# A change to a kernel

A Trainium2 kernel in raw Bass. Each change is traced through the code before it is run; then its result is given, and at the end why.

## The inputs

The reference program's inputs, by name, type and shape:

~~~text
x: float32 [625, 1024]
src: int32 [20625]
dst: int32 [20625]
edge_type_8: int32 [20625]
L0_gnn_weight: float32 [8, 1024, 1024]
L0_gnn_root: float32 [1024, 1024]
L0_gnn_bias: float32 [1024]
L0_gnn_w_gate: float32 [2048, 1024]
L0_gnn_b_gate: float32 [1024]
L0_ffn_weight_int8: int8 [1024, 1024]
L0_ffn_weight_scale: float32 [1024, 1]
L0_ffn_bias: float32 [1024]
L1_gnn_W: float32 [1024, 1024]
L1_gnn_b: float32 [1024]
L1_ffn_router_w: float32 [1024, 8]
L1_ffn_w1: float32 [8, 1024, 256]
L1_ffn_b1: float32 [8, 256]
L1_ffn_w2: float32 [8, 256, 1024]
L1_ffn_b2: float32 [8, 1024]
L1_ffn_sw1: float32 [1024, 256]
L1_ffn_sb1: float32 [256]
L1_ffn_sw2: float32 [256, 1024]
L1_ffn_sb2: float32 [1024]
~~~

## The kernel

This version passes the check below. Parts that the changes do not touch are left out, as marked.

~~~python
from contextlib import ExitStack
import numpy as np
import concourse.bass as bass
from concourse import mybir
F32 = mybir.dt.float32
F32R = mybir.dt.float32r
BF16 = mybir.dt.bfloat16
I32 = mybir.dt.int32
I8 = mybir.dt.int8
ALU = mybir.AluOpType
ACT = mybir.ActivationFunctionType
AX = mybir.AxisListType.X
N, D, R, E = 625, 1024, 8, 20625
P, C = 125, 5
NPAD = 626
# ... lines 16 to 24 left out
CAP = 196
HC = CAP // 2
# ... lines 27 to 31 left out
K2 = 73
# ... lines 33 to 41 left out
    def up(self, *events):
        self.n += self.step
        for ev in events:
            self.value_of[ev] = (self.sem, self.n)
        return self.sem, self.step
# ... lines 47 to 49 left out
    def wait_ge(self, sem, value):
        if self.had.get(id(sem), 0) < value:
            self.had[id(sem)] = value
            self.e.wait_ge(sem, value)
# ... lines 54 to 62 left out
class Banks:
# ... lines 64 to 66 left out
        self.turn, self.held, self.freed, self.of = 0, {}, [()] * NB, {}
    def take(self, name, *freed):
        while self.turn % NB in self.held.values():
            self.turn += 1
        b = self.turn % NB
        self.turn += 1
        self.held[name] = self.of[name] = b
        old = self.freed[b]
        self.freed[b] = freed or old
        return b, old
    def drop(self, *names):
        for name in names:
            del self.held[name]
def gnn_ffn_kernel(nc, x, src, dst, typ, w_root, w_rel, w_gate, w_gnn, w_e1, w_e2, w_s1, w_s2, w_int8,
# ... lines 81 to 89 left out
    with ExitStack() as ctx:
        def sb(name, shape, dt, where=ctx):
            return where.enter_context(nc.sbuf_tensor(name, shape, dt))
        phx = ExitStack()
# ... lines 94 to 105 stand in the diff
        sb("holex", [128, 2 * C * D - 16 * NPAD], F32)
        Uw = sb("U", [128, C, D], F32)
        stage = sb("stage", [128, 2, SW], F32)
# ... lines 109 to 112 left out
        Atot = sb("Atot", [P, C, N], F32, phx)
        phx.close()
        AT = sb("AT", [P, C, N], F32R)
# ... lines 116 to 118 left out
        ident = sb("ident", [128, 128], F32)
# ... lines 120 to 128 left out
        deg = sb("deg", [P, 4, C], F32)
# ... lines 130 to 136 left out
        rwh = sb("rwh", [128, 8, 8], F32R)
        rwl = sb("rwl", [128, 8, 8], F32R)
        b1s = sb("b1s", [128, 9, 2], F32)
        W8a = sb("W8a", [128, 4, D // 4], I32)
        ps = ctx.enter_context(nc.psum_tensor("ps", [128, NB, 512], F32))
# ... lines 142 to 168 left out
        ph0.close()
        ph3 = ExitStack()
        uTh = sb("uTh", [128, 8, NPAD], F32R, ph3)
        uTl = sb("uTl", [128, 8, NPAD], F32R, ph3)
        sb("hole3", [P, 2 * C * D - 16 * NPAD], F32, ph3)
# ... lines 174 to 213 stand in the diff
        value_of, counts, known = {}, [], []
        def count(name, step=1):
            counts.append(Count(ctx.enter_context(nc.semaphore(name)), value_of, step))
            return counts[-1]
        def at(*event):
            return value_of[event] if known else value_of.get(event, (None, 0))
        product = count("products_done")
        a_hi, v_lo, p_lo = count("act_high_parts"), count("dve_low_parts"), count("pool_low_parts")
        a_row, v_row, p_row = count("act_done"), count("dve_done"), count("pool_done")
        a_out, v_out = count("act_evicted"), count("dve_evicted")
# ... lines 224 to 246 left out
        banks = Banks()
# ... lines 248 to 273 left out
        for n in range(8):
            if n < 6:
                group(w_e1[n + 1], 128, *[("e1", n + 1, t) for t in range(4)])
            group(w_e2[n], 128, *[("e2", n, t // 2, t % 2) for t in range(4)])
            if n == 6:
# ... lines 279 to 285 stand in the diff
        def high_parts(e, on, to, split):
            for i in range(split[0], min(to, len(tiles))):
                if tiles[i][0] is None:
                    continue
                s, h, _ = places(i)
# ... lines 291 to 300 left out
                    e.tensor_tensor(l, s, h.bitcast(F32), ALU.subtract).then_inc(*own.up(("lo", i)))
# ... lines 302 to 309 left out
        x_stat = lambda k, c: (xTh[:, k, c * P:(c + 1) * P], xTl[:, k, c * P:(c + 1) * P])
        u_stat = lambda k, c: (uTh[:, k, c * P:(c + 1) * P], uTl[:, k, c * P:(c + 1) * P])
# ... lines 312 to 317 left out
        whole, rest = whole_[:, 0:C, 0:N], rest_[:, 0:C, 0:N]
        part_of = lambda t, i, j: t[:, i, j * P:(j + 1) * P]
        pairs = [(i, j) for i in range(C) for j in range(i)]
        swaps = lambda c: [(i, j) for a, b in pairs[2 * c:2 * c + 2] for i, j in ((a, b), (b, a))] + [(c, c)]
# ... lines 322 to 335 left out
        def sync(e, on):
# ... lines 337 to 344 left out
                if name[0] == "gate" and g <= tiles[tile["gate", 0, 4]][0]:
# ... lines 346 to 349 left out
            first = lambda *name: tiles[tile[name]][0]
# ... lines 351 to 426 left out
        def tensor(e, on):
            def turn(name, c, source, *ready):
# ... lines 429 to 438 left out
            def three(b, i, stats, first, last):
                rows = tiles[i][2]
                mh, ml = rh[0:rows, i % RT, :], rl[0:rows, i % RT, :]
                sh, sl = stats
                parts = [(sh, mh), (sh, ml)] + ([(sl, mh)] if sl is not None else [])
                for n, (a, m) in enumerate(parts):
                    ins = e.matmul(ps[0:P, b, :], a, m, start=first and n == 0, stop=last and n == len(parts) - 1)
                return ins
            def by_tile(name, first, K, stat, freed, ready=(), also=None):
                took = [banks.take((*name, c), freed(c)) for c in range(C)]
                for k in range(K):
                    for c, (b, old) in enumerate(took):
# ... lines 451 to 453 left out
                        ins = three(b, first + k, stat(k, c), k == 0, k == K - 1)
                        if k == K - 1:
                            ins.then_inc(*product.up((*name, c), *([("used", first + k)] if c == C - 1 else [])))
                        elif c == C - 1:
                            ins.then_inc(*product.up(("used", first + k)))
# ... lines 459 to 468 stand in the diff
                        ins = three(b, first + k, stat(k, c), k == 0, k == K - 1)
                        if k == K - 1:
                            ins.then_inc(*product.up((*name, c), *([("used", first + k)] if c == C - 1 else [])))
                        elif c == C - 1:
                            ins.then_inc(*product.up(("used", first + k)))
                        if k == K // 2:
                            middle(c)
                    between(c)
            def end_chunks(name):
                banks.drop(*[(*name, c) for c in range(C)])
            nothing = lambda c: None
# ... lines 480 to 490 left out
            for unit in range(R + 2):
                for hf in range(2):
                    freed = lambda c, unit=unit, hf=hf: ("u" if unit == 0 else "he", unit, c, hf) if unit else ("u", 0, c, hf)
                    first = unit_tile(unit, hf, 0)
# ... lines 495 to 530 left out
            took = [banks.take(("many", i)) for i in range(7)]
            on.wait_ge(*at("flag"))
            with e.If(e.value_load(many[0:1, 0:1])):
                many_products(e, Waiter(e), [ev for _, freed in took for ev in freed])
            banks.drop(*[("many", i) for i in range(7)])
            by_chunk(("spread", R - 1, 1), tile["h", R - 1, 1, 0], C, a_stat(R - 1), lambda c: ("u", R, c, 1), lambda c: (("adj", R - 1),),
                     lambda c: u_turn(c - 1) if c else None, nothing)
            end_chunks(("spread", R - 1, 1))
# ... lines 539 to 546 stand in the diff
                on.wait_ge(*at(*ev))
            e.transpose(ps[0:1, b, 0:P], qs[:, 0:1], ident[0:P, 0:P]).then_inc(*product.up(("q max turned",)))
            banks.drop(("q max",))
            b, freed = banks.take(("q all",), ("q scale",))
# ... lines 551 to 555 left out
            def quantised(c):
                b, freed = banks.take(("q", c), ("q turned", c))
                pb = ps[:, b, :].bitcast(BF16)
                on.wait_ge(*at("q", c))
                on.wait_ge(*at("identb"))
                for ev in freed:
                    on.wait_ge(*at(*ev))
                for k in range(8):
                    ins = e.transpose(pb[:, k * 128:k * 128 + P], xq[:, c, k * 128:(k + 1) * 128], identb[0:P, 0:P])
                ins.then_inc(*product.up(("q turn", c)))
                banks.drop(("q", c))
            quantised(0)
            quantised(1)
            for c in range(C):
                if c + 2 < C:
                    quantised(c + 2)
# ... lines 572 to 578 stand in the diff
                    for k in range(8):
                        ins = e.matmul(ps[0:P, b, :], xqT[:, k, c * P:(c + 1) * P], Wb[:, k, HALF[hf]], start=k == 0, stop=k == 7)
                    ins.then_inc(*product.up(("ffn", c, hf)))
# ... lines 582 to 601 stand in the diff
            with e.If(e.value_load(many[0:1, 0:1])):
                rest_products(e, Waiter(e), [ev for _, freed in took for ev in freed])
            banks.drop(*[("rest", c) for c in range(C + 2)])
# ... lines 605 to 619 left out
            def logits(v):
                v0, vn = HV[v]
                b, freed = banks.take(("logits", v), ("logits", v, "out"))
                on.wait_ge(*at("n4", "lo", (2, 4)[v], 1))
                on.wait_ge(*at("router low"))
# ... lines 625 to 631 stand in the diff
            def expert_in(n, halves, i0, th, tl, ready, freed, closes, also=None):
                took = {(f, v): banks.take(("in", n, f, v), freed(f, v)) for f in range(2) for v in halves}
                for t4 in range(4):
                    mh, ml = rh[:, (i0 + t4) % RT, :], rl[:, (i0 + t4) % RT, :]
                    for (f, v), (b, old) in took.items():
                        v0, vn = HV[v] if n == 8 else (0, CAP)
                        on.wait_ge(*at("lo", i0 + t4))
                        for ev in (*ready, *old):
                            on.wait_ge(*at(*ev))
                        for kk in range(2):
                            k = 2 * t4 + kk
                            ws = slice(kk * 256 + f * 128, kk * 256 + (f + 1) * 128)
                            for j, (a, m) in enumerate(((mh, th), (mh, tl), (ml, th))):
                                ins = e.matmul(ps[:, b, 0:vn], a[:, ws], m[:, k, v0:v0 + vn], start=k == 0 and j == 0, stop=k == 7 and j == 2)
                        done = [("used", i0 + t4)] if closes and f == 1 else []
                        ins.then_inc(*product.up(("in", n, f, v, t4), *done))
                    if also:
                        also(t4)
                banks.drop(*[("in", n, f, v) for f, v in took])
            def expert_turn(n):
                for j in range(2):
                    q, _ = xe_row(n, j)
# ... lines 654 to 665 left out
            def routed_out(n):
                freed = (lambda j, hf: ("own low", j, hf)) if n == 7 else (lambda j, hf: ("eo", n, j, hf))
                took = {(j, hf): banks.take(("out", n, j, hf), freed(j, hf)) for hf in range(2) for j in range(2)}
                for hf in range(2):
                    for k in range(2):
                        i = tile["e2", n, hf, k]
                        mh, ml = rh[:, i % RT, :], rl[:, i % RT, :]
                        for j in range(2):
                            b, old = took[j, hf]
# ... lines 675 to 706 left out
            def ranks(t4):
                if t4 == 2:
# ... lines 709 to 711 left out
                    on.wait_ge(*at("triu"))
                    for ev in freed:
                        on.wait_ge(*at(*ev))
# ... lines 715 to 721 stand in the diff
            for hf in range(2):
                by_tile(("shared", hf), tile["s2", hf, 0], 2, hs_stat, lambda c: ("y shared", c, hf), (("hl", 8, 1, 0), ("hl", 8, 1, 1)))
            pair = [banks.take(("comb", v), ("cT half", v)) for v in range(2)]
            on.wait_ge(*at("comb low"))
# ... lines 726 to 819 left out
        def scalar(e, on):
            split = [0]
            highs = lambda to: high_parts(e, on, to, split)
            def root(name, c):
# ... lines 824 to 826 left out
            def norm(name, c, *ready):
# ... lines 828 to 830 left out
                e.activation(U[:, c, :], X[:, c, :], ACT.Identity, bias=sm[:, 2, c:c + 1], scale=sm[:, 3, c:c + 1]).then_inc(*a_row.up((name, "norm", c)))
            def turned(name, c, th, *over):
                for q in range(2):
                    b = banks.of[name, "turn", c, q]
                    on.wait_ge(*at(name, "turned", c, q))
                    for ev in over:
# ... lines 837 to 844 stand in the diff
            def key_rows(g):
                on.wait_ge(*at("keys out"))
# ... lines 847 to 849 left out
            def adjacency_copy(r):
# ... lines 851 to 857 left out
                    on.wait_ge(*at("spread", r - 2, 1, C - 1))
                    on.wait_ge(*at("sources summed", r - 2))
# ... lines 860 to 866 stand in the diff
            root("n1", 1)
            highs(8)
# ... lines 869 to 908 left out
            for hf in range(2):
                for c in range(C):
                    on.wait_ge(*at("he", R + 1, c, hf))
                    on.wait_ge(*at("unit", R + 1, 1, C - 1))
                    e.copy(ZX[:, c, HALF[hf]], zx_place(c, hf)).then_inc(*a_row.up(("zx copied", hf)))
            for r in range(R):
                if r + 1 < R:
                    adjacency_copy(r + 1)
                if 3 <= r <= 7:
                    c = r - 3
# ... lines 919 to 924 stand in the diff
                turned("un", c - 1, uTh, *over_u)
            highs(tile["gate", 0, 0] + RT)
            on.wait_ge(*at("small"))
            e.copy(rwh[:], rw[:]).then_inc(*a_row.up(("router high",)))
            turned("un", C - 1, uTh, *over_u)
            for c in range(C):
                on.wait_ge(*at("un", "turned", c, 1))
                e.activation(U[:, c, :], U[:, c, :], ACT.Tanh).then_inc(*a_row.up(("tanh", c)))
            for c in range(C):
                on.wait_ge(*at("spread", R - 1, 1, C - 1))
# ... lines 935 to 963 stand in the diff
            def g_high(c, hf):
                on.wait_ge(*at("g", c, hf))
# ... lines 966 to 980 stand in the diff
                if c < C - 1:
                    norm("n4", c, ("g low", c, 0), ("g low", c, 1))
# ... lines 983 to 1008 left out
            def routed_out(n):
# ... lines 1010 to 1019 left out
                for j in range(2):
                    m = 2 * n + j
                    for hf in range(2):
                        on.wait_ge(*at("out", n, j, hf, 1))
                        on.wait_ge(*at("gnn end"))
                        on.wait_ge(*at("b2 low"))
                        if m >= 3:
# ... lines 1027 to 1034 stand in the diff
            on.wait_ge(*at("centred"))
            e.activation(ga[2][:], ga[1][:], ACT.Exp).then_inc(*a_row.up(("exp",)))
            highs(S1 + RT)
            silu(8, 0, hsm, ("gnn end",))
            silu(8, 1, hsm, ("gnn end",))
            highs(S1 + RT + 4)
            on.wait_ge(*at("comb turned"))
# ... lines 1042 to 1061 left out
        def vector(e, on):
            split = [0]
            lows = lambda to: low_parts(e, on, to, split, v_lo)
# ... lines 1065 to 1089 left out
            def turned(name, c, th, tl):
                for q in range(2):
                    b = banks.of[name, "turn", c, q]
                    h, l = (t[:, 4 * q:4 * q + 4, c * P:(c + 1) * P] for t in (th, tl))
                    on.wait_ge(*at(name, "hi", c, q))
                    e.tensor_tensor(l, ps[:, b, 0:4 * P].rearrange("p (k n) -> p k n", k=4), h.bitcast(F32), ALU.subtract).then_inc(
                        *v_out.up((name, "lo", c, q)))
# ... lines 1097 to 1214 left out
            def add_total(r):
# ... lines 1216 to 1218 left out
                    on.wait_ge(*at("total", r - 1))
                e.tensor_tensor(Atot[:].rearrange("p c i -> p (c i)"), acb[0][0:P, :] if r == 1 else Atot[:].rearrange("p c i -> p (c i)"), acb[r % 2][0:P, :],
# ... lines 1221 to 1226 stand in the diff
                    on.wait_ge(*at("counts summed"))
                    e.tensor_reduce(qs[:, 4:5], sm[:, 5, :], AX, ALU.max).then_inc(*v_row.up(("most of each",)))
                    on.wait_ge(*at("most turned"))
                    e.tensor_reduce(qs[0:1, 5:6], ps[0:1, banks.of["most",], 0:P], AX, ALU.max).then_inc(*v_out.up(("most",)))
# ... lines 1231 to 1243 left out
            def inverse_degrees():
                on.wait_ge(*at("degree root"))
                e.reciprocal(deg[:, 2, :], deg[:, 1, :]).then_inc(*v_row.up(("inverse",)))
                on.wait_ge(*at("inverse"))
                e.tensor_tensor(deg[:, 1, :], deg[:, 2, :], deg[:, 2, :], ALU.mult).then_inc(*v_row.up(("inverse 1",)))
                on.wait_ge(*at("inverse 1"))
                e.tensor_tensor(deg[:, 1, :], deg[:, 1, :], deg[:, 0, :], ALU.mult).then_inc(*v_row.up(("inverse 2",)))
                on.wait_ge(*at("inverse 2"))
# ... lines 1252 to 1257 stand in the diff
            lows(tile["gate", 0, 5])
            for c in range(C):
# ... lines 1260 to 1262 left out
                e.scalar_tensor_tensor(out=U[:, c, HALF[1]], in0=ps[0:P, banks.of["spread", R - 1, 1, c], :], scalar=rc[:, R - 1, c:c + 1],
                                       in1=U[:, c, HALF[1]], op0=ALU.mult, op1=ALU.add).then_inc(*v_out.up(("u", R, c, 1)))
                if c:
                    turned("un", c - 1, uTh, uTl)
            lows(tile["gate", 0, 0] + RT)
# ... lines 1268 to 1270 left out
            for c in range(C):
                on.wait_ge(*at("tanh", c))
                on.wait_ge(*at("xn", c))
                e.tensor_tensor(U[:, c, :], U[:, c, :], XL[:, c, :], ALU.subtract).then_inc(*v_row.up(("gap", c)))
            for c in range(C):
                on.wait_ge(*at("gate", 0, c))
                on.wait_ge(*at("zx copied", 0))
                e.tensor_tensor(ZX[:, c, HALF[0]], ps[0:P, banks.of["gate", 0, c], :], ZX[:, c, HALF[0]], ALU.add).then_inc(*v_out.up(("z", 0, c)))
                on.wait_ge(*at("z", 0, c))
# ... lines 1280 to 1287 stand in the diff
            stats("n2", 0, 0, X, ("x1", 0, 0))
            stats("n2", 1, 0, X, ("x1", 1, 0))
            for c in range(C):
                on.wait_ge(*at("gate", 1, c))
                on.wait_ge(*at("gap", c))
                e.tensor_tensor(U[:, c, HALF[1]], ps[0:P, banks.of["gate", 1, c], :], U[:, c, HALF[1]], ALU.mult).then_inc(*v_out.up(("z", 1, c)))
                on.wait_ge(*at("z", 1, c))
                on.wait_ge(*at("x plus z", c))
                e.tensor_tensor(X[:, c, HALF[1]], X[:, c, HALF[1]], U[:, c, HALF[1]], ALU.add).then_inc(*v_row.up(("x1", c, 1)))
                stats("n2", c, 1, X, ("x1", c, 1))
# ... lines 1298 to 1309 stand in the diff
            e.tensor_reduce(qs[0:1, 1:2], ps[0:1, banks.of["q max",], 0:P], AX, ALU.max).then_inc(*v_out.up(("q max row",)))
            on.wait_ge(*at("q max everywhere"))
            e.tensor_scalar(qs[:, 2:3], ps[0:P, banks.of["q all",], 0:1], 1.0 / 127.0, EPS, ALU.mult, ALU.max).then_inc(*v_out.up(("q scale",)))
            on.wait_ge(*at("q scale"))
            e.reciprocal(qs[:, 3:4], qs[:, 2:3]).then_inc(*v_row.up(("q inverse",)))
            for c in range(C):
                if c in (0, 2):
# ... lines 1317 to 1334 stand in the diff
                    on.wait_ge(*at("q magic", c))
                    e.scalar_tensor_tensor(out=U[:, c, HALF[hf]], in0=ps[0:P, banks.of["ffn", c, hf], :], scalar=qs[:, 2:3], in1=BA[:, HALF[hf]],
                                           op0=ALU.mult, op1=ALU.mult).then_inc(*v_out.up(("ffn scaled", c, hf)))
                if c == C - 1:
                    for hf in range(2):
                        on.wait_ge(*at("ffn scaled", c, hf))
# ... lines 1341 to 1347 stand in the diff
                finish("n3", c, X, c < C - 1)
            lows(G0 + 10)
            def g_out(c, hf):
                on.wait_ge(*at("gnn", hf, c))
                on.wait_ge(*at("nbias"))
                on.wait_ge(*at("n3", "turned", c, 1))
                e.tensor_tensor(U[:, c, HALF[hf]], ps[0:P, banks.of["gnn", hf, c], :], BA[:, HALF[hf]], ALU.add).then_inc(*v_out.up(("g", c, hf)))
                on.wait_ge(*at("g high", c, hf))
# ... lines 1356 to 1363 stand in the diff
                    g_out(c, hf)
            on.wait_ge(*at("flag"))
            with e.If(e.value_load(many[0:1, 0:1])):
                rest_vector(e, Waiter(e))
            for c in range(C):
                for hf in range(2):
                    on.wait_ge(*at("sum", c, hf))
                    on.wait_ge(*at("inverse root"))
                    e.scalar_tensor_tensor(out=X[:, c, HALF[hf]], in0=ps[0:P, banks.of["sum", c, hf], :], scalar=deg[:, 3, c:c + 1], in1=X[:, c, HALF[hf]],
# ... lines 1373 to 1384 stand in the diff
            on.wait_ge(*at("logits turned"))
            on.wait_ge(*at("gnn end"))
            e.tensor_copy(ga[0][:], ps[0:P, banks.of["logits turn",], 0:40].rearrange("p (c n) -> p c n", c=C)).then_inc(*v_out.up(("logits copied",)))
            col = lambda i: gs[:, i, :].unsqueeze(2).broadcast_to([P, C, 8])
# ... lines 1389 to 1417 left out
            def middle(n, v, hs, *over):
# ... lines 1419 to 1424 left out
                    e.tensor_copy(h, o).then_inc(*v_row.up(("hh", n, f, v)))
                    on.wait_ge(*at("hh", n, f, v))
                    e.tensor_tensor(l, o, h.bitcast(F32), ALU.subtract).then_inc(*v_row.up(("hl", n, f, v)))
# ... lines 1428 to 1436 left out
                e.tensor_tensor(off[:, :, c + 1, :], off[:, :, c, :], tot[:, :, c, :], ALU.add).then_inc(*v_row.up(("off", c + 1)))
            on.wait_ge(*at("off", C))
            e.tensor_tensor(pos[:], pos[:], off[:, :, 0:C, :], ALU.add).then_inc(*v_row.up(("pos",)))
# ... lines 1440 to 1450 left out
            e.tensor_tensor(sv[:].rearrange("p k c n -> p (k c) n"), pos[:].rearrange("p k c n -> p (k c) n"), ws8[:], ALU.add).then_inc(*v_row.up(("sv",)))
# ... lines 1452 to 1459 left out
            e.tensor_tensor(SI[0:P].rearrange("p k c -> p (k c)"), sif[:], dms[:], ALU.add).then_inc(*v_row.up(("SI",)))
# ... lines 1461 to 1466 left out
            e.tensor_scalar(SI7[0:P].rearrange("p k c -> p (k c)"), sif[:], dms7[:, 0:1], None, ALU.min).then_inc(*v_row.up(("SI7",)))
            e.tensor_tensor(p7[:].unsqueeze(2), sv[:].rearrange("p k c n -> p (k c) n")[:, :, 7:8], dms[:].unsqueeze(2), ALU.add).then_inc(*v_row.up(("p7s",)))
            on.wait_ge(*at("p7s"))
            e.tensor_tensor(p7[:, 0:C], p7[:, 0:C], p7[:, C:2 * C], ALU.min).then_inc(*v_row.up(("p7",)))
# ... lines 1471 to 1509 left out
                    e.scalar_tensor_tensor(out=X[:, c, HALF[hf]], in0=ps[0:P, banks.of["shared", hf, c], :], scalar=0.1, in1=X[:, c, HALF[hf]],
                                           op0=ALU.mult, op1=ALU.add).then_inc(*v_out.up(("y shared", c, hf)))
# ... lines 1512 to 1516 left out
            def slots(n):
                for j in range(2):
                    for k4 in range(2):
                        ks, cols = slice(4 * k4, 4 * k4 + 4), slice(j * HC, (j + 1) * HC)
# ... lines 1521 to 1608 left out
                e.tensor_tensor(rest[:, ic, 0:4 * P], ps[0:P, banks.of["rest", C], 0:4 * P], AT[:, ic, 0:4 * P].bitcast(F32), ALU.subtract).then_inc(*g_dve.up())
                e.tensor_tensor(rest[:, ic, 4 * P:N], ps[0:P, banks.of["rest", C + 1], 0:P], AT[:, ic, 4 * P:N].bitcast(F32), ALU.subtract).then_inc(
                    *g_dve.up(("g rest", ic)))
# ... lines 1612 to 1614 left out
                    e.scalar_tensor_tensor(out=X[:, c, HALF[hf]], in0=ps[0:P, banks.of["rest", c], :], scalar=deg[:, 3, c:c + 1], in1=X[:, c, HALF[hf]],
                                           op0=ALU.mult, op1=ALU.add).then_inc(*g_dve.up(("g x", hf)))
            on.wait_ge(*at("g x", 1))
        def pool(e, on):
            split = [0]
            lows = lambda to: low_parts(e, on, to, split, p_lo)
# ... lines 1621 to 1656 left out
            for c in range(C):
# ... lines 1658 to 1662 left out
                e.tensor_tensor(X[:, c, HALF[1]], X[:, c, HALF[1]], ZX[:, c, HALF[1]], ALU.add).then_inc(*p_row.up(("x plus z", c)))
            for c in range(C):
                on.wait_ge(*at("z gap", c))
                on.wait_ge(*at("x plus xn", c))
                e.tensor_tensor(X[:, c, HALF[0]], X[:, c, HALF[0]], U[:, c, HALF[0]], ALU.add).then_inc(*p_row.up(("x1", c, 0)))
            for c in range(C):
# ... lines 1669 to 1677 stand in the diff
                    for hf in range(2):
                        on.wait_ge(*at("ffn scaled", c, hf))
                        on.wait_ge(*at("x plus fbias", c))
                        e.tensor_tensor(X[:, c, HALF[hf]], X[:, c, HALF[hf]], U[:, c, HALF[hf]], ALU.add).then_inc(*p_row.up(("x2", c, hf)))
# ... lines 1682 to 1759 left out
        def _(eng):
            tensor(eng, Waiter(eng))
        @block.sync
        def _(eng):
            sync(eng, Waiter(eng))
        @block.gpsimd
        def _(eng):
            pool(eng, Waiter(eng))
        @block.scalar
        def _(eng):
            scalar(eng, Waiter(eng))
        @block.vector
        def _(eng):
# ... lines 1773 to 1783 left out
    def up(w):
        return w.reshape(-1, 8, 128, 256).transpose(0, 2, 1, 3).reshape(-1, 128, 2048)
# ... lines 1786 to 1816 left out
~~~

## The check

Each version is built for the chip and then run in the instruction-level simulator with its race detector on. The run must end, and the outputs must be finite and agree with the reference within bounds. A version can fail by a data race, a semaphore race, a deadlock, NaN or inf, wrong values, a read of memory that it has not written, or a refusal by the build. The simulator fills memory that was never written with NaN and refuses most reads of bytes that still belong to an earlier tile.

## Change 1, to the kernel above

~~~diff
--- before.py
+++ after.py
@@ -94,12 +94,33 @@
         ZX = sb("ZX", [P, C, D], F32, phx)
         XLw = sb("XL", [128, C, D], F32, phx)
         phx.close()
-        xeh = sb("xeh", [128, 2, 8, CAP], F32R, phx)
-        xel = sb("xel", [128, 2, 8, CAP], F32R, phx)
+        Wb = sb("Wb", [128, 8, D], BF16, phx)
+        xq = sb("xq", [P, C, D], BF16, phx)
+        xqT = sb("xqT", [128, 8, N], BF16, phx)
         phx.close()
-        G = sb("G", [128, 2 * C, D], F32, phx)
+        gh = sb("gh", [P, C, D], F32R, phx)
+        gl = sb("gl", [P, C, D], F32R, phx)
         phx.close()
-        whole_, rest_ = (sb(n, [P, 8, NPAD], F32, phx) for n in ("whole", "rest"))
+        S7 = sb("S7", [HC, 2, N], F32R, phx)
+        phx.close()
+        hsm, hsh, hsl = (sb(n, [128, 2, NPAD], t, phx) for n, t in (("hsm", F32), ("hsh", F32R), ("hsl", F32R)))
+        hm, hh, hl = (sb(n, [128, 2, 2, CAP], t, phx) for n, t in (("hm", F32), ("hh", F32R), ("hl", F32R)))
+        SI = sb("SI", [128, 2, C], I32, phx)
+        SI7 = sb("SI7", [128, 2, C], I32, phx)
+        ws8 = sb("ws8", [P, 2 * C, 8], F32, phx)
+        p7 = sb("p7", [P, 2 * C], F32, phx)
+        sv = sb("sv", [P, 2, C, 8], F32, phx)
+        sif = sb("sif", [P, 2 * C], F32, phx)
+        b2s = sb("b2s", [K2, D], F32R, phx)
+        cT = sb("cT", [K2, N], F32R, phx)
+        ga = [sb(f"ga{i}", [P, C, 8], F32, phx) for i in range(8)]
+        gs = sb("gs", [P, 10, C], F32, phx)
+        MK = sb("MK", [P, 2, C, 8], F32, phx)
+        tot = sb("tot", [P, 2, C, 8], F32, phx)
+        off = sb("off", [P, 2, C + 1, 8], F32, phx)
+        pos = sb("pos", [P, 2, C, 8], F32, phx)
+        comb = sb("comb", [P, C, K2], F32, phx)
+        combh = sb("combh", [P, C, 9], F32R, phx)
         phx.close()
         xTh = sb("xTh", [128, 8, NPAD], F32R)
         xTl = sb("xTl", [128, 8, NPAD], F32R)
@@ -174,40 +195,18 @@
         X = sb("X", [P, C, D], F32, ph3)
         ph3.close()
         ph4 = ExitStack()
-        Wb = sb("Wb", [128, 8, D], BF16, ph4)
-        xq = sb("xq", [P, C, D], BF16, ph4)
-        xqT = sb("xqT", [128, 8, N], BF16, ph4)
-        ph4.close()
-        ph4 = ExitStack()
         sb("hole4", [128, 3 * C * D], F32, ph4)
         W8b = sb("W8b", [128, 4, D // 4], I32, ph4)
         ph4.close()
         ph5 = ExitStack()
-        gh = sb("gh", [P, C, D], F32R, ph5)
-        gl = sb("gl", [P, C, D], F32R, ph5)
+        xeh = sb("xeh", [128, 2, 8, CAP], F32R, ph5)
+        xel = sb("xel", [128, 2, 8, CAP], F32R, ph5)
         ph5.close()
         ph6 = ExitStack()
-        S7 = sb("S7", [HC, 2, N], F32R, ph6)
+        G = sb("G", [128, 2 * C, D], F32, ph6)
         ph6.close()
         ph6 = ExitStack()
-        hsm, hsh, hsl = (sb(n, [128, 2, NPAD], t, ph6) for n, t in (("hsm", F32), ("hsh", F32R), ("hsl", F32R)))
-        hm, hh, hl = (sb(n, [128, 2, 2, CAP], t, ph6) for n, t in (("hm", F32), ("hh", F32R), ("hl", F32R)))
-        SI = sb("SI", [128, 2, C], I32, ph6)
-        SI7 = sb("SI7", [128, 2, C], I32, ph6)
-        ws8 = sb("ws8", [P, 2 * C, 8], F32, ph6)
-        p7 = sb("p7", [P, 2 * C], F32, ph6)
-        sv = sb("sv", [P, 2, C, 8], F32, ph6)
-        sif = sb("sif", [P, 2 * C], F32, ph6)
-        b2s = sb("b2s", [K2, D], F32R, ph6)
-        cT = sb("cT", [K2, N], F32R, ph6)
-        ga = [sb(f"ga{i}", [P, C, 8], F32, ph6) for i in range(8)]
-        gs = sb("gs", [P, 10, C], F32, ph6)
-        MK = sb("MK", [P, 2, C, 8], F32, ph6)
-        tot = sb("tot", [P, 2, C, 8], F32, ph6)
-        off = sb("off", [P, 2, C + 1, 8], F32, ph6)
-        pos = sb("pos", [P, 2, C, 8], F32, ph6)
-        comb = sb("comb", [P, C, K2], F32, ph6)
-        combh = sb("combh", [P, C, 9], F32R, ph6)
+        whole_, rest_ = (sb(n, [P, 8, NPAD], F32, ph6) for n in ("whole", "rest"))
         ph6.close()
         lgT = BA[0:8, 0:N]
         cn = st[:].rearrange("p c a b -> p (c a b)")[:, 0:R * C].rearrange("p (r c) -> p r c", r=R)
@@ -279,7 +278,7 @@
                 group(w_e1[7], 128, *[("e1", 7, t) for t in range(4)])
         unit_tile = lambda unit, hf, k: tile[("root", hf, k) if unit == 0 else ("rel", unit - 1, hf, k) if unit <= R else ("zx", hf, k)]
         G0, S1 = tile["gnn", 0, 0], tile["s1", 0]
-        pool_lo = [*range(G0 + 2, G0 + 10)]
+        pool_lo = [*range(G0 + 6, G0 + 10)]
         def places(i):
             g, t, rows = tiles[i]
             return stage[0:rows, g % 2, t * 512:(t + 1) * 512], rh[0:rows, i % RT, :], rl[0:rows, i % RT, :]
@@ -459,10 +458,17 @@
                     if also:
                         also(k)
                 banks.drop(*[(*name, c) for c in range(C)])
-            def by_chunk(name, first, K, stat, freed, ready, between, middle):
+            def by_chunk(name, first, K, stat, freed, ready, between, middle, lead=0):
                 took = [banks.take((*name, c), freed(c)) for c in range(C)]
+                for k in range(lead):
+                    for c, (b, old) in enumerate(took):
+                        on.wait_ge(*at("lo", first + k))
+                        for ev in (*ready(c), *(old if k == 0 else ())):
+                            on.wait_ge(*at(*ev))
+                        ins = three(b, first + k, stat(k, c), k == 0, False)
+                    ins.then_inc(*product.up(("used", first + k)))
                 for c, (b, old) in enumerate(took):
-                    for k in range(K):
+                    for k in range(lead, K):
                         on.wait_ge(*at("lo", first + k))
                         for ev in (*ready(c), *(old if k == 0 else ())):
                             on.wait_ge(*at(*ev))
@@ -539,8 +545,19 @@
             by_chunk(("gate", 0), tile["gate", 0, 0], 8, u_stat, lambda c: ("z", 0, c), lambda c: (("un", "lo", c, 1),),
                      lambda c: u_turn(C - 1) if c == 0 else None, nothing)
             end_chunks(("gate", 0))
-            by_chunk(("gate", 1), tile["gate", 1, 0], 8, u_stat, lambda c: ("z", 1, c), lambda c: (), nothing, nothing)
+            by_chunk(("gate", 1), tile["gate", 1, 0], 8, u_stat, lambda c: ("z", 1, c), lambda c: (), nothing, nothing, 2)
             end_chunks(("gate", 1))
+            for c in range(C):
+                pair = [banks.take(("adj turn", c, v), ("at", c)) for v in range(2)]
+                on.wait_ge(*at("self loops"))
+                on.wait_ge(*at("degree"))
+                for _, freed in pair:
+                    for ev in freed:
+                        on.wait_ge(*at(*ev))
+                for n, (i, j) in enumerate(swaps(c)):
+                    ins = e.transpose(ps[0:P, pair[n // 4][0], n % 4 * P:n % 4 * P + P], part_of(Atot, i, j), ident[0:P, 0:P])
+                ins.then_inc(*product.up(("adj turned", c)))
+                banks.drop(("adj turn", c, 0), ("adj turn", c, 1))
             b, freed = banks.take(("q max",), ("q max row",))
             on.wait_ge(*at("q max column"))
             for ev in freed:
@@ -572,7 +589,6 @@
                 for hf in range(2):
                     b, freed = banks.take(("ffn", c, hf), ("ffn scaled", c, hf))
                     on.wait_ge(*at("q turned", c))
-                    on.wait_ge(*at("wb", 0))
                     on.wait_ge(*at("wb", 7))
                     for ev in freed:
                         on.wait_ge(*at(*ev))
@@ -582,20 +598,10 @@
                     banks.drop(("ffn", c, hf))
                 if c > 1:
                     turn("n3", c - 2, U, ("n3", "norm", c - 2))
-                pair = [banks.take(("adj turn", c, v), ("at", c)) for v in range(2)]
-                on.wait_ge(*at("self loops"))
-                on.wait_ge(*at("degree"))
-                for _, freed in pair:
-                    for ev in freed:
-                        on.wait_ge(*at(*ev))
-                for n, (i, j) in enumerate(swaps(c)):
-                    ins = e.transpose(ps[0:P, pair[n // 4][0], n % 4 * P:n % 4 * P + P], part_of(Atot, i, j), ident[0:P, 0:P])
-                ins.then_inc(*product.up(("adj turned", c)))
-                banks.drop(("adj turn", c, 0), ("adj turn", c, 1))
-            by_chunk(("gnn", 0), G0, 8, x_stat, lambda c: ("g", c, 0), lambda c: (("n3", "lo", c, 1),),
+            by_chunk(("gnn", 0), G0, 8, u_stat, lambda c: ("g", c, 0), lambda c: (("n3", "lo", c, 1),),
                      lambda c: turn("n3", C - 2 + c, U, ("n3", "norm", C - 2 + c)) if c < 2 else None, nothing)
             end_chunks(("gnn", 0))
-            by_chunk(("gnn", 1), tile["gnn", 1, 0], 8, x_stat, lambda c: ("g", c, 1), lambda c: (), nothing, nothing)
+            by_chunk(("gnn", 1), tile["gnn", 1, 0], 8, u_stat, lambda c: ("g", c, 1), lambda c: (), nothing, nothing)
             end_chunks(("gnn", 1))
             took = [banks.take(("rest", c)) for c in range(C + 2)]
             on.wait_ge(*at("flag"))
@@ -625,7 +631,7 @@
                 for ev in freed:
                     on.wait_ge(*at(*ev))
                 for k in range(8):
-                    for n, (s, m) in enumerate(((rwh, xTh), (rwl, xTh), (rwh, xTl))):
+                    for n, (s, m) in enumerate(((rwh, uTh), (rwl, uTh), (rwh, uTl))):
                         ins = e.matmul(ps[0:8, b, 0:vn], s[:, k, :], m[:, k, v0:v0 + vn], start=k == 0 and n == 0, stop=k == 7 and n == 2)
                 ins.then_inc(*product.up(("logits", v)))
                 banks.drop(("logits", v))
@@ -715,7 +721,7 @@
                     e.matmul(ps[0:P, b, 0:80], triu[0:P, 0:P], m, start=True, stop=True)
                     e.matmul(ps[0:P, b, 80:160], onesf[0:P, 0:P], m, start=True, stop=True).then_inc(*product.up(("ranks",)))
                     banks.drop(("rank",))
-            shared = lambda v, closes: expert_in(8, (v,), S1, xTh, xTl, (("n4", "lo", C - 1, 1), ("pad again",)), lambda f, v: ("hm", 8, f, v), closes,
+            shared = lambda v, closes: expert_in(8, (v,), S1, uTh, uTl, (("n4", "lo", C - 1, 1), ("pad again",)), lambda f, v: ("hm", 8, f, v), closes,
                                                  None if v else ranks)
             shared(0, False)
             shared(1, True)
@@ -837,8 +843,8 @@
                         on.wait_ge(*at(*ev))
                     e.copy(th[:, 4 * q:4 * q + 4, c * P:(c + 1) * P], ps[:, b, 0:4 * P].rearrange("p (k n) -> p k n", k=4)).then_inc(
                         *a_out.up((name, "hi", c, q)))
-            def pads(name, how, *ready):
-                for t in (xTh, xTl):
+            def pads(name, tiles2, how, *ready):
+                for t in tiles2:
                     for ev in ready:
                         on.wait_ge(*at(*ev))
                     e.activation(t[:, :, N:NPAD], onesf[:, 0:8].unsqueeze(2), how, scale=0.0).then_inc(*a_row.up((name,)))
@@ -860,7 +866,7 @@
                 e.copy(Ar[:, r % 2, :, :].rearrange("p c i -> p (c i)"), acb[r % 2][0:P, :]).then_inc(*a_row.up(("adj", r)))
             for i, a in enumerate((src, dst, typ)):
                 e.dma_start(er[i][:], a.rearrange("(p t) -> p t", p=TK)).then_inc(*d_edge.up(("edges",)))
-            pads("pad", ACT.Sqrt, ("ones",))
+            pads("pad", (xTh, xTl), ACT.Sqrt, ("ones",))
             root("n1", 0)
             highs(4)
             turned("n1", 0, xTh, ("pad",))
@@ -919,6 +925,8 @@
                     on.wait_ge(*at("x again"))
                     on.wait_ge(*at("keep"))
                     e.activation(XL[:, c, :], XL[:, c, :], ACT.Identity, bias=keep[0][:, c:c + 1], scale=sm[:, 3, c:c + 1]).then_inc(*a_row.up(("xn", c)))
+            on.wait_ge(*at("degree"))
+            e.activation(deg[:, 1, :], deg[:, 0, :], ACT.Sqrt).then_inc(*a_row.up(("degree root",)))
             highs(tile["gate", 0, 5])
             over_u = (("flag",), ("counts", R - 1), ("spread", R - 2, 1, C - 1), ("total", R - 1))
             for c in range(1, C):
@@ -935,29 +943,45 @@
                 on.wait_ge(*at("xn", c))
                 e.activation(X[:, c, :], XL[:, c, :], ACT.Identity, bias=mv[:, c, 0:1], scale=keep[1][:, c:c + 1]).then_inc(*a_row.up(("x plus xn", c)))
             highs(tile["gate", 1, 0] + RT)
-            on.wait_ge(*at("degree"))
-            e.activation(deg[:, 1, :], deg[:, 0, :], ACT.Sqrt).then_inc(*a_row.up(("degree root",)))
+            def int8_weights(*ks):
+                for k in ks:
+                    on.wait_ge(*at("w8"))
+                    on.wait_ge(*at("x plus z", C - 1))
+                    on.wait_ge(*at("z gap", C - 1))
+                    e.copy(Wb[:, k, :], (W8a if k < 4 else W8b)[:, k % 4, :].bitcast(I8)).then_inc(*a_row.up(("wb", k)))
+            int8_weights(0, 1, 2)
             for c in range(C):
                 root("n2", c)
                 if c < C - 1:
                     norm("n2", c)
-            w8 = lambda k: (W8a if k < 4 else W8b)[:, k % 4, :].bitcast(I8)
-            for k in range(1, 8):
-                on.wait_ge(*at("w8"))
-                on.wait_ge(*at("gate", 1, C - 1))
-                e.copy(Wb[:, k, :], w8(k)).then_inc(*a_row.up(("wb", k)))
-            for c in (1, 3, 4):
+                if c < 3:
+                    int8_weights(*range(3 + 2 * c, min(5 + 2 * c, 8)))
+            for c in range(C):
+                on.wait_ge(*at("adj turned", c))
+                for n, (i, j) in enumerate(swaps(c)):
+                    e.copy(part_of(AT, j, i), ps[0:P, banks.of["adj turn", c, n // 4], n % 4 * P:n % 4 * P + P]).then_inc(*a_out.up(("at", c)))
+            def magic(c):
                 on.wait_ge(*at("q inverse"))
                 on.wait_ge(*at("row max", c))
                 e.activation(U[:, c, :], U[:, c, :], ACT.Identity, bias=magt[:, 0:1], scale=qs[:, 3:4]).then_inc(*a_row.up(("q magic", c)))
-            pads("pad again", ACT.Copy, ("x1", C - 1, 0), ("x1", C - 1, 1))
+            def quantised(c):
+                pb = ps[:, banks.of["q", c], :].bitcast(BF16)
+                on.wait_ge(*at("q turn", c))
+                on.wait_ge(*at("gap", C - 1))
+                e.copy(xqT[:, :, c * P:(c + 1) * P], pb.rearrange("p (k n) -> p k n", k=8)[:, :, 0:P]).then_inc(*a_out.up(("q turned", c)))
+            highs(G0 + 6)
+            magic(1)
+            magic(3)
+            quantised(0)
+            magic(4)
+            quantised(1)
+            pads("pad again", (uTh, uTl), ACT.Copy, ("x1", C - 1, 0), ("x1", C - 1, 1))
             for c in range(C):
                 highs(G0 + 2 + 2 * min(c + 1, 4))
+                if c + 2 < C:
+                    quantised(c + 2)
                 if c > 1:
-                    turned("n3", c - 2, xTh)
-                on.wait_ge(*at("adj turned", c))
-                for n, (i, j) in enumerate(swaps(c)):
-                    e.copy(part_of(AT, j, i), ps[0:P, banks.of["adj turn", c, n // 4], n % 4 * P:n % 4 * P + P]).then_inc(*a_out.up(("at", c)))
+                    turned("n3", c - 2, uTh)
                 root("n3", c)
                 if c < C - 1:
                     norm("n3", c)
@@ -966,15 +990,15 @@
                 on.wait_ge(*at("inverse root"))
                 on.wait_ge(*at("ffn", C - 1, 1))
                 e.activation(gh[:, c, HALF[hf]], U[:, c, HALF[hf]], ACT.Copy, scale=deg[:, 3, c:c + 1]).then_inc(*a_row.up(("g high", c, hf)))
-            turned("n3", C - 2, xTh)
-            turned("n3", C - 1, xTh)
+            turned("n3", C - 2, uTh)
+            turned("n3", C - 1, uTh)
             highs(G0 + 18)
             for hf in range(2):
                 for c in range(C):
                     g_high(c, hf)
             for c in range(C):
                 if c > 1:
-                    turned("n4", c - 2, xTh)
+                    turned("n4", c - 2, uTh)
                 root("n4", c)
                 if c > 1:
                     highs(S1 + 2 + 2 * (c - 1))
@@ -1027,8 +1051,8 @@
                             on.wait_ge(*at("eo out", (m - 3) // 2, (m - 3) % 2))
                         e.copy(EOs[:, m % 3, HALF[hf]], ps[0:HC, banks.of["out", n, j, hf], :]).then_inc(*a_out.up(("eo", n, j, hf)))
             logits(0)
-            turned("n4", C - 2, xTh)
-            turned("n4", C - 1, xTh)
+            turned("n4", C - 2, uTh)
+            turned("n4", C - 1, uTh)
             logits(1)
             on.wait_ge(*at("b2"))
             e.copy(b2s[:], EOs[0:K2, 0, :]).then_inc(*a_row.up(("b2 high",)))
@@ -1221,6 +1245,9 @@
                                 ALU.add).then_inc(*v_row.up(("total", r)))
             for r in range(R):
                 sources_summed(r)
+                if r == R - 1:
+                    on.wait_ge(*at("self loops"))
+                    e.tensor_reduce(deg[:, 0, :], Atot[:], AX, ALU.add).then_inc(*v_row.up(("degree",)))
                 mean_scales(r)
                 if r == R - 1:
                     e.tensor_reduce(sm[:, 5, :], cn.rearrange("p r c -> p c r"), AX, ALU.add).then_inc(*v_row.up(("counts summed",)))
@@ -1252,6 +1279,7 @@
                 e.tensor_scalar(deg[:, 1, :], deg[:, 1, :], -0.5, 1.5, ALU.mult, ALU.add).then_inc(*v_row.up(("inverse 3",)))
                 on.wait_ge(*at("inverse 3"))
                 e.tensor_tensor(deg[:, 3, :], deg[:, 2, :], deg[:, 1, :], ALU.mult).then_inc(*v_row.up(("inverse root",)))
+            inverse_degrees()
             on.wait_ge(*at("flag"))
             with e.If(e.value_load(many[0:1, 0:1])):
                 many_vector(e, Waiter(e))
@@ -1280,8 +1308,6 @@
                 on.wait_ge(*at("gap", c))
                 e.tensor_tensor(U[:, c, HALF[0]], ZX[:, c, HALF[0]], U[:, c, HALF[0]], ALU.mult).then_inc(*v_row.up(("z gap", c)))
             lows(tile["gate", 1, 0] + RT)
-            on.wait_ge(*at("self loops"))
-            e.tensor_reduce(deg[:, 0, :], Atot[:], AX, ALU.add).then_inc(*v_row.up(("degree",)))
             def row_max(c):
                 on.wait_ge(*at("n2", "norm", c))
                 e.tensor_reduce(sm[:, 4, c:c + 1], U[:, c, :], AX, ALU.max, apply_absolute_value=True).then_inc(*v_row.up(("row max", c)))
@@ -1298,12 +1324,10 @@
                 if c + 2 < C:
                     stats("n2", c + 2, 0, X, ("x1", c + 2, 0))
                 begin("n2", c)
-                if c and c < C - 1:
+                if c:
                     row_max(c - 1)
                 finish("n2", c, X, c < C - 1)
-            row_max(C - 2)
             row_max(C - 1)
-            inverse_degrees()
             on.wait_ge(*at("row max", C - 1))
             e.tensor_reduce(qs[:, 0:1], sm[:, 4, :], AX, ALU.max).then_inc(*v_row.up(("q max column",)))
             on.wait_ge(*at("q max turned"))
@@ -1317,18 +1341,11 @@
                     on.wait_ge(*at("q inverse"))
                     e.tensor_scalar(U[:, c, :], U[:, c, :], qs[:, 3:4], MAGIC, ALU.mult, ALU.add).then_inc(*v_row.up(("q magic", c)))
                 on.wait_ge(*at("q magic", c))
-                on.wait_ge(*at("gate", 1, C - 1))
+                on.wait_ge(*at("x plus z", C - 1))
+                on.wait_ge(*at("x plus xn", C - 1))
                 e.tensor_scalar(xq[:, c, :], U[:, c, :], -MAGIC, 127.0, ALU.add, ALU.min).then_inc(*v_row.up(("q", c)))
-            def quantised(c):
-                pb = ps[:, banks.of["q", c], :].bitcast(BF16)
-                on.wait_ge(*at("q turn", c))
-                e.tensor_scalar(xqT[:, :, c * P:(c + 1) * P], pb.rearrange("p (k n) -> p k n", k=8)[:, :, 0:P], -128.0, None, ALU.max).then_inc(
-                    *v_out.up(("q turned", c)))
-            quantised(0)
-            quantised(1)
-            for c in range(C):
-                if c + 2 < C:
-                    quantised(c + 2)
+            lows(G0 + 6)
+            for c in range(C):
                 for hf in range(2):
                     on.wait_ge(*at("ffn", c, hf))
                     on.wait_ge(*at("wscale"))
@@ -1341,7 +1358,7 @@
                         on.wait_ge(*at("x plus fbias", c))
                         e.tensor_tensor(X[:, c, HALF[hf]], X[:, c, HALF[hf]], U[:, c, HALF[hf]], ALU.add).then_inc(*v_row.up(("x2", c, hf)))
                 if c > 1:
-                    turned("n3", c - 2, xTh, xTl)
+                    turned("n3", c - 2, uTh, uTl)
                 for hf in range(2):
                     stats("n3", c, hf, X, ("x2", c, hf))
                 begin("n3", c)
@@ -1356,8 +1373,8 @@
                 on.wait_ge(*at("ffn", C - 1, 1))
                 e.scalar_tensor_tensor(out=gl[:, c, HALF[hf]], in0=U[:, c, HALF[hf]], scalar=deg[:, 3, c:c + 1], in1=gh[:, c, HALF[hf]].bitcast(F32),
                                        op0=ALU.mult, op1=ALU.subtract).then_inc(*v_row.up(("g low", c, hf)))
-            turned("n3", C - 2, xTh, xTl)
-            turned("n3", C - 1, xTh, xTl)
+            turned("n3", C - 2, uTh, uTl)
+            turned("n3", C - 1, uTh, uTl)
             lows(G0 + 18)
             for hf in range(2):
                 for c in range(C):
@@ -1373,12 +1390,12 @@
                                            op0=ALU.mult, op1=ALU.add).then_inc(*v_out.up(("x3", c, hf)))
                     stats("n4", c, hf, X, ("x3", c, hf))
                     if hf == 1 and c > 1:
-                        turned("n4", c - 2, xTh, xTl)
+                        turned("n4", c - 2, uTh, uTl)
                 begin("n4", c)
                 finish("n4", c, X, c < C - 1, ("g low", c, 0), ("g low", c, 1))
             lows(S1 + 4)
-            turned("n4", C - 2, xTh, xTl)
-            turned("n4", C - 1, xTh, xTl)
+            turned("n4", C - 2, uTh, uTl)
+            turned("n4", C - 1, uTh, uTl)
             lows(S1 + 6)
             on.wait_ge(*at("b2 high"))
             e.tensor_tensor(b2s[32:41, :], EOs[32:41, 0, :], b2s[32:41, :].bitcast(F32), ALU.subtract).then_inc(*v_row.up(("b2 low",)))
@@ -1669,9 +1686,6 @@
                 on.wait_ge(*at("n2", "norm", c))
                 on.wait_ge(*at("fbias"))
                 e.tensor_tensor(X[:, c, :], X[:, c, :], BB[:], ALU.add).then_inc(*p_row.up(("x plus fbias", c)))
-            on.wait_ge(*at("w8"))
-            on.wait_ge(*at("gate", 1, C - 1))
-            e.tensor_copy(Wb[:, 0, :], W8a[:, 0, :].bitcast(I8)).then_inc(*p_row.up(("wb", 0)))
             split[0] = G0 + 2
             for c in range(C):
                 if c < C - 1:
~~~

### Trace

1. Diff in order.
- `xeh`, `xel`, `G`, `whole_`, `rest_` leave the `phx` overlay for the one that starts at `uTh`. `Wb`, `xq`, `xqT`, `gh`, `gl`, `S7` and the router and hidden tiles go the other way.
- `pool_lo` shrinks to G0+6..G0+9.
- `by_chunk` gets `lead`; gate 1 passes 2.
- The adjacency transposes move before `q max`. The `("wb", 0)` wait goes.
- n3 and n4 use `uTh`/`uTl`.
- Scalar: `pads` takes its tiles, the degree root is earlier, all `Wb` casts, the `at` copies and the `xqT` copies are placed anew.
- Vector: `degree` and `inverse_degrees()` are earlier, `row_max` is reordered, `quantised` goes, `lows(G0 + 6)` is added.
- Pool: the cast of `Wb[:, 0, :]` goes.

2. Space. Call the `phx` base A. `xTh` and `xTl` are 8*626*4 = 20032 bytes each and `holex` is 40960-40064 = 896, so A spans 40960 bytes. `Wb` 16384 + `xq` 10240 + `xqT` 10000 = 36624. `gh` + `gl` = 40960 exactly. The router group is 15024 for `hsm/hsh/hsl`, 9408 for `hm/hh/hl`, 4096 `b2s`, 2500 `cT`, and about 5264 for the small ones: about 36300. All fit. Call the `uTh` base B: 40960 bytes up to `X`. `xeh` + `xel` = 25088, `G` = 40960 and `whole_` + `rest_` = 40064 stop short of `X`. No growth.

3. `Wb` at A 0..16384 covers `ZX` for c 0..3. Who still reads `ZX`? Vector `("z gap", c)` reads half 0 and pool `("x plus z", c)` half 1. `int8_weights` waits for both at C-1, which closes it. The dropped `("gate", 1, C-1)` wait guarded `uTh`, which `Wb` no longer covers.

4. `xq` at 16384..26624 covers the last row of `ZX` and `XL` up to 6144. Vector waits `("x plus z", C - 1)` and `("x plus xn", C - 1)`. Its own `gap` and `z gap` reads precede the pool's `("x1", c, 0)`, which `stats` waits for. Ordered.

5. `xqT` at 26624..36624 is `XL` 6144..16144, written by scalar. `gap` is waited for at C-1. Scalar's own last `XL` read is `x plus xn`, which pool's x1 waits for, and that leads through n2 to `q turn`. Ordered by semaphores.

6. `gh`/`gl` now lie over `Wb`, `xq`, `xqT`. Both writers wait `("ffn", C - 1, 1)`. The products read `Wb` and `xqT`, and the `q` transposes of `xq` are earlier on TensorE; the Trainium skill, in "TensorE: Matmul & The Clock Gate", says matmuls start and complete in program order. Closed.

7. n3 into `uTh`. Could gate 1 still read it? `("n3", "turned")` follows n3 norm, x2 and an ffn product, later than gate 1. `pads("pad again", (uTh, uTl), ...)` writes only column 625, while `u_stat` ends at 625. `logits` and `shared` both read `uTh`/`uTl`, matching the writers. No leftover `xTh` appears among the printed n3/n4 lines.

8. `xeh`, `G`, `whole_` over B. In the old layout these lay over the tiles that held n3/n4; they do again. The router tiles again share space with `gh`/`gl`, and `ga`/`hsm` writes wait `gnn end`. The writers of `xeh`, `S7` and `whole` are in lines left out; nothing printed contradicts the exchange.

9. `by_chunk` with lead 2. k=0: c=0..4, `start` true, old bank events waited for, `used` on c=4. k=1: no start, `used` on c=4. Then c=0, k=2..7; at k=7 stop and `("gate", 1, 0)`; c=4 adds `used` for 2..7. Each bank starts once, and five distinct banks are held, so no group clears another's written-bits. `old` need not be waited for again. Every tile gets `used` once.

10. Adjacency. `swaps(c)` gives five blocks, four in one bank and one in the next. Five trips take ten banks, so c=4 reuses c=0's and waits `("at", 0)`. Could that deadlock? Scalar copies `at` after its n2 loop, which needs vector's begin/finish only. Vector waits for `q max turned` after `q max column`, beyond n2. No cycle. `AT` shares bytes with `Atot`: both blocks of a pair are turned before `adj turned` releases their overwrite, and TensorE waits `degree`, so the reduction has finished.

11. `Wb` trips: 0,1,2; then 3,4; 5,6; `range(7, 8)` gives 7. All eight are on one engine, so `("wb", 7)` on the same semaphore covers the rest, including the removed pool cast.

12. Scalar order: `highs(G0 + 6)`, magic 1, magic 3, quantised 0, magic 4, quantised 1. Vector needs magic 1 for q 1, 3 for q 3, 4 for q 4. Quantised 0 needs only q 0, so magic 4 is reached. Loop: c=0 quantised 2, c=1 quantised 3, c=2 quantised 4 then `turned` n3 0. TensorE issues quantised 4 before ffn 2 and turn n3 0. Vector evicts ffn 2 before waiting for n3 0 `hi`. Moves forward at c=0, 2 and 4.

13. The new `e.copy` reads bf16 PSUM on ScalarE and writes bf16 SBUF: legal by the PSUM page, which allows ScalarE any read dtype. Losing the -128 clamp: the scale is row max / 127, so values stay near -127, an exact bf16 integer. Values hold.

14. Tiles. `highs(tile["gate", 1, 0] + RT)` was followed by pool's `split[0] = G0 + 2`, so RT looks like 10. G0+5 then reuses the slot of gate-1 tile 3, whose `used` comes in the last gate-1 chunk, before anything here waits on scalar. Vector's `lows(G0 + 6)` supplies G0+2..G0+5; pool keeps G0+6..9. The ownership test lies in left-out lines, but uses one list for both engines presumably.

15. `row_max`: c=4 does row 3 after scalar's norm 3, then row 4 after `finish`. All five precede the column maximum. `("x1", ...)` dependencies are unchanged.

16. Early `degree`. Vector at r=7 waits `self loops` before `mean_scales(7)`. If `self loops` needs `("total", 7)` and `add_total(7)` came later in that trip, vector would stop. The calls of `add_total` and the `self loops` producer are left out. Scalar copies adjacency r+1 during trip r, which suits a total made one trip ahead, but this does not prove it. The printed lines show no cycle. Scalar's root waits `degree` after its r loop, and vector's `inverse_degrees()` comes after its own loop: no mutual wait. `deg` rows 0..3 keep their chain.

17. Weighing. No fault is established. The riskiest new access is the `Wb` and `xqT` write over `ZX`/`XL`, closed by the waits on `x plus z`, `z gap` and `gap` at C-1. The remaining doubt is a hang at the earlier `self loops` wait, then an unseen wait tied to the old layout. The forecast is a pass.

Verdict before the run: it passes the check (chance of passing: 77 in 100).

### Result

The version passed the check.

## Why change 1 passed

A near version failed with a data race:

~~~text
RaceCondition: Single-core race (core 0)
WRITE(xTl) without proper synchronization with prior op WRITE(xq) which is DVE instruction #844, but this WRITE is only synchronized with DVE instructions through #841.
Prior Instruction I-13011 : DVE TensorScalarPtr wait:S[act_done]>=61 out=[dt.bfloat16@xq_set+3072:[[5120, 125], [1, 1024]]] in=[dt.float32@U_set+3072:[[5120, 125], [1, 1024]], -12582912, 127] op0=AluOpType.add reverse0=False op1=AluOpType.min reverse1=False apply_transpose=False is_tensor_scalar_addr=False is_scalar_tensor_tensor=False is_tensor_tensor_scan=False negate_second_output=False  update:S[dve_done]++1
[cut]
~~~

From that version to this one:

~~~diff
--- before.py
+++ after.py
@@ -844,6 +844,6 @@
                     e.copy(th[:, 4 * q:4 * q + 4, c * P:(c + 1) * P], ps[:, b, 0:4 * P].rearrange("p (k n) -> p k n", k=4)).then_inc(
                         *a_out.up((name, "hi", c, q)))
-            def pads(name, how, *ready):
-                for t in (xTh, xTl):
+            def pads(name, tiles2, how, *ready):
+                for t in tiles2:
                     for ev in ready:
                         on.wait_ge(*at(*ev))
@@ -867,5 +867,5 @@
             for i, a in enumerate((src, dst, typ)):
                 e.dma_start(er[i][:], a.rearrange("(p t) -> p t", p=TK)).then_inc(*d_edge.up(("edges",)))
-            pads("pad", ACT.Sqrt, ("ones",))
+            pads("pad", (xTh, xTl), ACT.Sqrt, ("ones",))
             root("n1", 0)
             highs(4)
@@ -976,5 +976,5 @@
             magic(4)
             quantised(1)
-            pads("pad again", ACT.Copy, ("x1", C - 1, 0), ("x1", C - 1, 1))
+            pads("pad again", (uTh, uTl), ACT.Copy, ("x1", C - 1, 0), ("x1", C - 1, 1))
             for c in range(C):
                 highs(G0 + 2 + 2 * min(c + 1, 4))
~~~

This version holds because the pad write moved with its consumer. The change puts `Wb`, `xq` and `xqT` on the bytes of `xTh`/`xTl`. `xTl` starts at byte 20032 of that region and `xq` covers 16384 to 26624. Row 3 of `xq` is 22528 to 24576, and the first pad element of `xTl` (k=0, column 625) is at 22532.

The near version still ran `for t in (xTh, xTl):` inside `pads`, so "pad again" wrote there after `quantised(1)`. The message names exactly this: WRITE(xTl) against the DVE write `xq_set+3072`, which is row 3 in elements (3 × 1024), with synchronisation only through #841 where #844 was needed. The same loop also hit bytes of `Wb`, and would have left column 625 of `uTh`/`uTl`, read by `shared`, without its pad (not run).

`pads("pad again", (uTh, uTl), ACT.Copy, ...)` puts the write in column 625 of the new stationary tiles. Gate 1 reads only columns below 625, and the `x1` waits come after its products. The deciding rule comes from the code's overlay and the message: writes of different engines to the bytes that two tiles share need a semaphore path between them.

On a chip. No chip run of this version is shown, and a pass in the simulator leaves that open.

The trace in hindsight. The forecast was right. Step 7 decided it: it placed "pad again" in `uTh`/`uTl`, column 625, outside `u_stat`. It did not say what the old target would have hit, and step 17 ranked the `Wb` and `xqT` writes as riskiest instead of this one. One step has a false premise: step 13 calls the scale "row max / 127", but `qs[:, 2:3]` is made from `q all` after the `q max` transpose and a second maximum, so it is the maximum over all rows divided by 127; its conclusion that values stay near -127 still holds. The recount agrees: 36624 bytes for the int8 group, 36292 for the router group, `Wb` row 7 from `range(7, 8)`, five blocks per `swaps(c)`. Step 14 rested on a guessed `RT` and an unseen ownership test, step 16 on the unseen `add_total` and `self loops` order, step 8 on unseen writers, and step 10 on an unprinted `NB`. The pass settles the doubts in steps 14 and 16 for the simulator: no hang there and no tile left without a low part.

To carry over. When a change moves a tile's role to another buffer and lays new tiles over the old one, check every helper that names the old buffer in its body, pad columns included, and compute which new tile owns those bytes at that time.
